# A change to a kernel

A Trainium2 kernel in raw Bass. Each change is traced through the code before it is run; then its result is given, and at the end why.

## The inputs

From the reference program:

~~~python
kernel_name = 'mk_perceiver_d2_seqx_r8_5d47d2'
~~~

The reference program's inputs, by name, type and shape:

~~~text
x: float32 [2, 128, 256]
ctx_2048: float32 [2, 2048, 256]
itok_BxS_0_1023: int32 [2, 128]
L0_xattn_W_kvc: float32 [256, 64]
L0_xattn_W_dq: float32 [256, 96]
L0_xattn_W_uq: float32 [96, 2048]
L0_xattn_W_qr: float32 [96, 1024]
L0_xattn_W_uk: float32 [64, 2048]
L0_xattn_W_kr: float32 [64, 64]
L0_xattn_W_uv: float32 [64, 2048]
L0_xattn_W_o: float32 [2048, 256]
L0_attn_W_in: float32 [1024, 256]
L0_attn_conv_w: float32 [512, 4]
L0_attn_conv_b: float32 [512]
L0_attn_W_x: float32 [160, 512]
L0_attn_W_dt: float32 [512, 128]
L0_attn_b_dt: float32 [512]
L0_attn_A_log: float32 [512, 16]
L0_attn_Dp: float32 [512]
L0_attn_W_out: float32 [256, 512]
L0_ffn_W1: float32 [1024, 256]
L0_ffn_W2: float32 [256, 1024]
L1_xattn_Wq: float32 [256, 256]
L1_xattn_bq: float32 [256]
L1_xattn_Wkv: float32 [256, 512]
L1_xattn_bkv: float32 [512]
L1_xattn_Wp: float32 [256, 256]
L1_xattn_bp: float32 [256]
L1_attn_weight_qkv: float32 [768, 256]
L1_attn_weight_out: float32 [256, 256]
L1_ffn_router_weight: float32 [8, 256]
L1_ffn_sh_gate: float32 [1024, 256]
L1_ffn_sh_up: float32 [1024, 256]
L1_ffn_sh_down: float32 [256, 1024]
L1_ffn_r_gate: float32 [128, 256]
L1_ffn_r_up: float32 [128, 256]
L1_ffn_r_down: float32 [256, 128]
~~~

## The kernel

This version passes the check below. Parts that the changes do not touch are left out, as marked.

~~~python
from contextlib import ExitStack
import concourse.bass as bass
from concourse import mybir
ALU = mybir.AluOpType
ACT = mybir.ActivationFunctionType
AX = mybir.AxisListType
F32 = mybir.dt.float32
BF16 = mybir.dt.bfloat16
F16 = mybir.dt.float16
U8 = mybir.dt.uint8
I32 = mybir.dt.int32
P = 128
B, L, D = 2, 128, 256
T = B * L
CH = D // P
NKEY = 2048
KEYS = B * NKEY
# ... lines 18 to 20 left out
H = 16
HD, KVC, QC, R = 128, 64, 96, 64
LOOKBACK = 8
WIN = LOOKBACK + 1
GQ = P // H
NG = T // GQ
GB = NG // B
GK = GQ * WIN
GK1 = GK + 1
MLA_SCALE = float((HD + R) ** -0.5)
# ... lines 31 to 35 left out
HW = D // H
PAIRS = H // 2
PR = 2 * 3 * HW
CK = 512
CT = CK // P
NC = KEYS // CK
KT = KEYS // P
QMAX = 127.0
# ... lines 44 to 50 stand in the diff
W3 = 2 * (CH * D + D) + CH * 3 * D + CH * D + 2 * CH * (FF + P) + (FT + 1) * D + CH * E
ARENA = 40400
KV_LINKS = 3
# ... lines 54 to 59 stand in the diff
    def __call__(self, ins):
# ... lines 61 to 67 stand in the diff
        def sem(name):
            return ctx.enter_context(nc.semaphore(name))
        def dram(name, shape, dt):
            return nc.dram_tensor(name, shape, dt).ap()
        ps = ctx.enter_context(nc.psum_tensor("ps", [P, 8, 512], F32))
        cst = sb("cst", [P, CST])
        ident, qcos, qsin = cst[:, 0:128], cst[:, 128:256], cst[:, 256:384]
        ones, negdiag, jidx = cst[:, 384:512], cst[:, 512:520], cst[:, 520:529]
# ... lines 76 to 84 left out
        w1 = sb("w1", [P, W1])
        vrow = sb("vrow", [P, PAIRS, KT * 2 * HW], F16)
        arena = sb("arena", [P, ARENA])
        at = [0]
        def phase(start=0):
            at[0] = start
        def take(shape, dt=F32, rows=P):
            n = 1
            for s in shape:
                n *= s
            words = n if dt in (F32, I32) else (n + 1) // 2 if dt in (BF16, F16) else n // 4
            a = arena[0:rows, at[0]:at[0] + words]
            at[0] += words
            assert at[0] <= ARENA, (at[0], ARENA)
            if dt != F32:
                a = a.bitcast(dt)
            if len(shape) > 1:
                names = "abcd"[:len(shape)]
# ... lines 103 to 120 stand in the diff
        w_o = take([H, D])
        w_vo = take([PAIRS, D])
        g_at = at[0]
        grow = take([B, WIN * D])
        r_at = at[0]
        rrow = take([B, WIN * 2 * R])
        gT_at = at[0]
        gT = take([CH, WIN, P])
        krow = take([B, WIN, 2 * KVC])
        kcat = take([B, WIN, P])
        qT = take([NG, H, GQ])
        q_cT = take([T])
        rq = take([2, 2, 2, T])
        rk = take([2, 2, 3, R])
# ... lines 135 to 142 left out
        kid = take([NG, WIN])
        ge = take([NG, WIN])
# ... lines 145 to 148 left out
        mT = take([B * CH])
        phase(g_at)
        pT = take([NG, P])
        phase(r_at)
# ... lines 153 to 162 stand in the diff
            taken[0] += n
            return w1[:, taken[0] - n:taken[0]]
        w_in = part(CH * 2 * DI).rearrange("p (c n) -> p c n", c=CH)
# ... lines 166 to 173 left out
        assert taken[0] == W1
        phase()
# ... lines 176 to 181 left out
        bcT = take([T], rows=2 * DS)
# ... lines 183 to 190 left out
        w2_at = at[0]
        w2 = take([W2])
        cx = take([CT, D])
        cT = take([CH, CK])
        kmx = take([CT * H])
        ksc = take([CT * H])
        krs = take([CT * H])
        vq_at = at[0]
        kb = take([CT, D])
        tq = take([CT * H, HW])
        kq = take([CT * H, HW])
        r1 = take([CT * H, HW])
        k3 = take([CT, H, 3, HW], BF16)
        ktc = take([PAIRS, CK], BF16, rows=PR)
# ... lines 205 to 208 left out
        phase(vq_at)
        vqb = take([CH, KEYS], BF16)
        w_f1 = w2[:, 0:CH * FF].rearrange("p (c n) -> p c n", c=CH)
        w_f2 = w2[:, CH * FF:CH * FF + FT * D].rearrange("p (c n) -> p c n", c=FT)
        phase()
        hq = take([FT, T])
        aT = take([FT, T])
        assert at[0] <= w2_at
        phase()
        kqs = take([2, KEYS + 2 * T], BF16, rows=PR)
# ... lines 219 to 223 left out
        oall = take([PAIRS, 4, HW])
        zall = take([PAIRS, 4])
# ... lines 226 to 231 left out
        tail_at = at[0]
        qz = take([PAIRS, 2, T], BF16, rows=PR)
        sqa = take([PAIRS, 8])
        hmask = take([2], rows=PR)
# ... lines 236 to 240 left out
        phase(tail_at)
        onrm = take([B, D])
        rz = take([PAIRS * 4])
# ... lines 244 to 261 left out
        w3_at = max(at[0], tail_at + 3100)
        phase(w3_at)
# ... lines 264 to 267 left out
        w3a = at[0] - w3_at
# ... lines 269 to 271 left out
        w_su = take([CH, FF + P])
        w_sd = take([FT + 1, D])
        w_rt = take([CH, E])
# ... lines 275 to 294 stand in the diff
        mla_done = sem("mla_done")
        ld_w2 = sem("ld_w2")
        cx_tr = sem("cx_tr")
# ... lines 298 to 314 left out
        st_out = sem("st_out")
        half = sem("half")
        ln_var = sem("ln_var")
# ... lines 318 to 324 stand in the diff
        krs_ready = sem("krs_ready")
        tq_ready = sem("tq_ready")
        k_int = sem("k_int")
# ... lines 328 to 331 left out
        mx_ready = sem("mx_ready")
        mx_scaled = sem("mx_scaled")
        nb_ready = sem("nb_ready")
# ... lines 335 to 353 stand in the diff
        xz_sb = sem("xz_sb")
        aneg_ready = sem("aneg_ready")
        conv = sem("conv")
# ... lines 357 to 385 left out
        te_ready = sem("te_ready")
        moe_gu = sem("moe_gu")
        moe_h = sem("moe_h")
# ... lines 389 to 400 stand in the diff
        xc_ready = sem("xc_ready")
        skip = sem("skip")
        kb_sb = sem("kb_sb")
# ... lines 404 to 416 left out
        kt_scr = dram("kt_scr", (PR, PAIRS, KEYS), BF16)
        kv_scr = dram("kv_scr", (T, WIN, KVC), F32)
        bc_scr = dram("bc_scr", (DS, 2, T), F32)
        def bank(k, at_, n, row=0, rows=P):
            return ps[row:row + rows, k, at_:at_ + n]
        block = ctx.enter_context(nc.Block())
        @block.sync
        def _(sp):
            sp.dma_start(seg_i[:, :], seg_d).then_inc(ld_seg, 16)
            sp.dma_start(xres[:, :, :], x_d).then_inc(ld_x, 16)
# ... lines 427 to 448 stand in the diff
            sp.dma_start(bc_scr.rearrange("s a t -> a s t"), bcT[0:2 * DS, :]).then_inc(st_bc, 16)
            sp.wait_ge(st_bc, 16)
            sp.wait_ge(mla_done, 1)
            sp.dma_start(w2[:, :], w2_d).then_inc(ld_w2, 16)
            with sp.Fori(0, NC) as i:
                key0, states = sp.snap(i * CK), [sp.snap(2 * i + s) for s in range(2)]
                sp.wait_ge(cx_tr, i + 1)
                sp.dma_start(cx[:, :, :], ctx_d[bass.ds(key0, CK), :].rearrange("(p t) d -> p t d", t=CT)).then_inc(ld_cx, 16)
# ... lines 457 to 465 left out
            sp.wait_ge(kt_stored, 16 * NC + 16)
            sp.dma_start(w3[:, 0:w3a], w3_d[:, 0:w3a]).then_inc(ld_w3a, 16)
            sp.dma_start(w3[:, w3a:W3], w3_d[:, w3a:W3]).then_inc(ld_w3b, 16)
# ... lines 469 to 474 left out
            def pair_values(it, kk, n):
                sp.dma_start(sqs[:, kk, :], sqa[:, bass.ds(n, 1), :].rearrange("q o n -> q (o n)")).then_inc(ld_sqs[kk], 16)
                sp.dma_start(vss[:, kk, :], vrow[:, bass.ds(n, 1), :].rearrange("k o n -> k (o n)")).then_inc(ld_vss[kk], 16)
# ... lines 478 to 488 left out
            sp.dma_start(out_d, xres[:, :, :]).then_inc(st_out, 16)
            sp.wait_ge(st_out, 16)
        @block.gpsimd
        def _(pool):
            pool.memset(neghalf[:, :], -0.5).then_inc(half, 1)
            pool.wait_ge(half, 1)
# ... lines 495 to 499 left out
            for b in range(B):
                pool.indirect_dma_start(grow[:, b, :], None, ctx_d, bass.IndirectOffsetOnAxis(ap=idx[:, b:b + 1], axis=0))\
                    .then_inc(got_rows[b], 16)
# ... lines 503 to 508 stand in the diff
                pool.wait_ge(ld_b[s], 16 * i + 16)
                pool.wait_ge(h_ready, 2 * i + s + 1)
                pool.tensor_tensor(dbx[:, s], u[:, :, :], bc[:, s, 0, :].unsqueeze(1).broadcast_to([P, ET, T]), ALU.mult)\
# ... lines 512 to 514 left out
            wide = [P, CT * H, HW]
            def scaled(i):
                pool.wait_ge(krs_ready, i + 1)
                pool.tensor_tensor(tq[:, :, :], kb.rearrange("p t (h d) -> p (t h) d", h=H),
                                   krs.unsqueeze(2).broadcast_to(wide), ALU.mult).then_inc(tq_ready, 1)
            def quantised(i):
                pool.wait_ge(k_int, i + 1)
                pool.tensor_tensor(kq[:, :, :], tq[:, :, :], ksc.unsqueeze(2).broadcast_to(wide), ALU.mult).then_inc(kq_ready, 1)
# ... lines 523 to 525 left out
            with pool.Fori(0, NC - 1) as i:
# ... lines 527 to 530 left out
            quantised(NC - 1)
            root(2)
            root(3)
            pool.wait_ge(pe_step, FF_OUT)
            pool.memset(hmask[0:PR, :], 1.0).then_inc(hmask_set, 1)
            pool.wait_ge(hmask_set, 1)
            pool.affine_select(out=hmask[0:PR, 0:1], in_=hmask[0:PR, 0:1], compare_op=ALU.is_ge, fill=0.0, base=PR // 2 - 1,
                               pattern=[[0, 1]], channel_multiplier=-1).then_inc(hmask_set, 1)
            pool.affine_select(out=hmask[0:PR, 1:2], in_=hmask[0:PR, 1:2], compare_op=ALU.is_ge, fill=0.0, base=-(PR // 2),
# ... lines 540 to 560 left out
        def _(act):
            link = Chain(act, act_chain)
            def columns(k):
                act.wait_ge(ln_tr, k + 1)
# ... lines 565 to 570 stand in the diff
                               bank(n, 0, 512, 0, QC).rearrange("p (h k) -> p h k", h=8), ACT.Copy).then_inc(wabs_sb, 1)
# ... lines 572 to 599 stand in the diff
                    act.activation(krow[:, b, 3 * f:3 * f + 3, 0:KVC],
                                   bank(6 + n % 2, 0, 3 * P).rearrange("p (j k) -> p j k", j=3)[:, :, 0:KVC], ACT.Copy)\
                       .then_inc(kc_sb, 1)
            for n in range(6):
# ... lines 604 to 619 stand in the diff
                               .rearrange("p (g r) -> p g r", g=4), ACT.Copy).then_inc(pt_sb, 1)
            columns(1)
            for m in range(4):
                act.wait_ge(xz, m + 1)
                if m < 2:
                    act.activation(xpad[:, 2 * m:2 * m + 2, :, DC - 1:LP], bank(m, 0, 512)
                                   .rearrange("p (t b l) -> p t b l", t=2, b=B), ACT.Copy).then_inc(xz_sb, 1)
                else:
                    act.activation(zT[:, (m - 2) * 512:(m - 1) * 512], bank(m, 0, 512), ACT.Copy).then_inc(xz_sb, 1)
            act.wait_ge(ld_w1, 16)
            link(act.activation(aneg[:, :, :], a_log, ACT.Exp))
            act.activation(aneg[:, :, :], aneg[:, :, :], ACT.Copy, scale=-1.0).then_inc(aneg_ready, 1)
            act.wait_ge(conv, 1)
            act.activation(th[:, :], acc.rearrange("p t n -> p (t n)"), ACT.Tanh, scale=0.5).then_inc(xc_tanh, 1)
            act.wait_ge(pe_step, DBC)
            act.activation(dtT[:, :], bank(4, 0, T), ACT.Copy).then_inc(dt_sb, 1)
            act.activation(bcT[0:2 * DS, :], bank(4, T, T, 0, 2 * DS), ACT.Copy).then_inc(dt_sb, 1)
            act.wait_ge(dlin_ps, 1)
            link(act.activation(th[:, :], acc.rearrange("p t n -> p (t n)"), ACT.Abs))
            link(act.activation(th[:, :], th[:, :], ACT.Exp, scale=-1.0))
# ... lines 640 to 642 left out
            def decay(i, s):
                act.wait_ge(h_ready, 2 * i + s + 1)
                for t in range(ET):
                    ins = act.activation(dA[:, s, t, :].rearrange("p (b l) -> p b l", b=B)[:, :, 1:L],
                                         delta[:, t, :].rearrange("p (b l) -> p b l", b=B)[:, :, 1:L], ACT.Exp,
                                         scale=aneg[:, t, bass.ds(2 * i + s, 1)])
# ... lines 649 to 652 left out
            def context_columns(i):
                act.wait_ge(cx_tr, i + 2)
                act.wait_ge(v_ps, 2 * i + 2)
                for c in range(CH):
                    act.activation(cT[:, c, :], bank(c, 0, CK), ACT.Copy).then_inc(cT_sb, 1)
# ... lines 658 to 662 left out
            def first_part(i):
                act.wait_ge(kq_ready, i + 2)
                act.wait_ge(ktc_tr, 4 * i + 1)
                act.activation(k3.rearrange("k t h a d -> k (t h) a d")[:, :, 0, :], kq[:, :, :], ACT.Copy).then_inc(k_hi, 1)
            def second_part(i):
                act.wait_ge(r1_ready, i + 1)
                act.activation(k3.rearrange("k t h a d -> k (t h) a d")[:, :, 1, :], r1[:, :, :], ACT.Copy).then_inc(k_hi, 1)
            def key_columns(i):
                for n in (0, 2):
# ... lines 672 to 674 left out
                    act.activation(ktc[:, 2 * n:2 * n + 2, :].rearrange("p a k -> p (a k)"),
                                   bank(4 + n % 2, 0, 512, 0, PR).bitcast(BF16), ACT.Copy).then_inc(ktc_sb[0], 1)
# ... lines 677 to 684 left out
            with act.Fori(0, NC - 1) as i:
# ... lines 686 to 693 left out
            first_part(NC - 1)
            second_part(NC - 1)
            key_columns(NC - 1)
            keys_out(NC - 1)
            act.wait_ge(vsc_ready, 1)
            for m in range(CH):
                act.activation(vT[:, m, :], vT[:, m, :], ACT.Identity, bias=cst[:, 529:530], scale=vrs[:, m:m + 1]).then_inc(v_round, 1)
            act.activation(th[:, :], zT[:, :], ACT.Tanh, scale=0.5).then_inc(z_tanh, 1)
# ... lines 702 to 713 left out
            def probabilities(it, j, half):
# ... lines 715 to 723 left out
                act.activation(out8[:, :, :, :, 0], s_sb[:, j % 2, keys].rearrange("q (n a w) -> q n a w", a=2, w=P), ACT.Exp,
                               bias=nb[:, j % 2:j % 2 + 1], scale=sqs[:, kk, j % 4:j % 4 + 1],
                               accum_out=zs[:, kk, half, j % 4:j % 4 + 1]).then_inc(p_ready, 1)
# ... lines 727 to 740 left out
            for half in range(2):
                probabilities(0, 0, half)
# ... lines 743 to 748 left out
            act.wait_ge(pe_step, ON_TR)
            for c in range(CH):
                act.activation(onT[:, c, :], bank(4, c * T, T), ACT.Copy, scale=vsc[:, c:c + 1]).then_inc(on_cols, 1)
            columns(4)
            act.wait_ge(pe_step, QKV)
            act.activation(q1[:, :], bank(2, 0, D), ACT.Copy, scale=HW ** -0.5).then_inc(q1_sb, 1)
            act.activation(orow[:, 0, :], bank(0, D, D), ACT.Copy).then_inc(oa_rows, 1)
# ... lines 756 to 758 left out
            act.activation(oaT.rearrange("p c t -> p (c t)"), bank(3, 0, 512), ACT.Copy).then_inc(oa_cols, 1)
# ... lines 760 to 762 left out
            for m in range(FT + 1):
# ... lines 764 to 766 left out
                act.activation(tg[:, m % 2, :], bank(m % 4, 0, T), ACT.Tanh, scale=0.5).then_inc(moe_t, 1)
        @block.vector
        def _(dve):
# ... lines 770 to 788 left out
            link(dve.tensor_scalar(base[:, :], segf[:, :], float(-LOOKBACK), float(NKEY - WIN), ALU.add, ALU.min))
            link(dve.tensor_scalar(base[:, :], base[:, :], 0.0, None, ALU.max))
            dve.tensor_copy(idx[:, B:2 * B], base[:, :])
            for b in range(B):
                ins = dve.tensor_scalar(idx[:, b:b + 1], base[:, b:b + 1], float(b * NKEY), None, ALU.add)
# ... lines 794 to 798 left out
            link(dve.tensor_scalar(baseg[:, :], low[:, :], float(NKEY - WIN), 0.0, ALU.min, ALU.max))
            wide = [P, NG, WIN]
            link(dve.tensor_tensor(kid, baseg.unsqueeze(2).broadcast_to(wide), jidx.unsqueeze(1).broadcast_to(wide), ALU.add))
            link(dve.tensor_tensor(ge, kid, low.unsqueeze(2).broadcast_to(wide), ALU.is_ge))
            link(dve.tensor_tensor(kid, kid, segh.unsqueeze(2).broadcast_to(wide), ALU.is_le))
# ... lines 804 to 807 left out
            full = [P, NG, WIN, GQ]
            link(dve.tensor_tensor(mask[:, :, 0:GK].rearrange("p g (j i) -> p g j i", j=WIN),
                                   ge.unsqueeze(3).broadcast_to(full),
                                   negdiag.unsqueeze(1).unsqueeze(1).broadcast_to(full), ALU.add))
            dve.tensor_copy(sc[:, :, GK:GK1], mask[:, :, GK:GK1])
            for p in range(PAIRS):
                dve.wait_ge(qpair, p + 1)
                four = [R, 2, B, L]
                cosb = qcos[R:2 * R, :].unsqueeze(1).unsqueeze(1).broadcast_to(four)
                sinb = qsin[R:2 * R, :].unsqueeze(1).unsqueeze(1).broadcast_to(four)
                r = rq[R:2 * R, p % 2]
                if p >= 2:
                    dve.wait_ge(qr_sb, p - 1)
# ... lines 821 to 830 stand in the diff
                    dve.wait_ge(got_rope[b], 16)
                dve.wait_ge(kc_sb, n + 1)
                if n >= 2:
                    dve.wait_ge(kr_sb, n - 1)
                r = rk[:, n % 2]
                raw = bank(6 + n % 2, 0, 3 * P).rearrange("p (j k) -> p j k", j=3)[:, :, KVC:2 * KVC]
                cs_ = rrow[:, b, :].rearrange("p (j k) -> p j k", j=WIN)[:, 3 * f:3 * f + 3, :]
                dve.tensor_tensor(r[:, 0], raw, cs_[:, :, 0:R], ALU.mult)
                dve.tensor_tensor(r[:, 1, :, 0:R // 2], raw[:, :, R // 2:R], cs_[:, :, R:R + R // 2], ALU.mult)
                ins = dve.tensor_tensor(r[:, 1, :, R // 2:R], raw[:, :, 0:R // 2], cs_[:, :, R + R // 2:2 * R], ALU.mult)
                ins.then_inc(kr_ps, 1)
                dve.wait_ge(kr_ps, n + 1)
                dve.tensor_tensor(krow[:, b, 3 * f:3 * f + 3, KVC:2 * KVC], r[:, 0], r[:, 1], ALU.add).then_inc(kr_sb, 1)
            for n in range(8):
# ... lines 845 to 847 left out
                if n % 4 == 3:
                    b = n // 4
                    s = sc[:, b * GB:(b + 1) * GB, :]
                    dve.wait_ge(sc_ps, n + 1)
# ... lines 852 to 861 stand in the diff
                link(dve.tensor_reduce(m, s, AX.X, ALU.add))
                link(dve.reciprocal(m, m))
                dve.tensor_tensor(s, s, m.unsqueeze(2).broadcast_to([P, GB, GK1]), ALU.mult).then_inc(probs, 1)
            for n in range(4):
                dve.wait_ge(pv0, n + 1)
                dve.tensor_copy(oT.rearrange("k p (g i) -> k g p i", i=GQ)[:, 8 * n:8 * n + 8],
                                bank(4 + n % 2, 0, 512).rearrange("k (g p i) -> k g p i", g=8, p=PAIRS)).then_inc(ot_sb, 1)
            dve.wait_ge(pe_step, MLA_OUT)
# ... lines 870 to 875 left out
            dve.wait_ge(ld_w1, 16)
# ... lines 877 to 895 left out
            dve.wait_ge(pe_step, DLIN)
# ... lines 897 to 912 left out
            def state(i, s):
# ... lines 914 to 920 left out
                dve.tensor_tensor(hc[:, s], hst[:, s, :].rearrange("p (t n) -> p t n", t=ET),
                                  bc[:, s, 1, :].unsqueeze(1).broadcast_to([P, ET, T]), ALU.mult).then_inc(hc_made, 1)
            k3v = k3.rearrange("k t h a d -> k (t h) a d")
            def scale_of(i):
                dve.wait_ge(kq_ready, i + 1)
                for n in range(2):
                    dve.wait_ge(k_ps, 2 * i + n + 1)
                    dve.tensor_tensor(kb[:, 2 * n:2 * n + 2, :], bank(2 + n, 0, 512).rearrange("p (t d) -> p t d", t=2),
                                      b_k.unsqueeze(1).broadcast_to([P, 2, D]), ALU.add).then_inc(kb_sb, 1)
# ... lines 930 to 971 left out
            dve.wait_ge(v_sb, 2 * NC + 2)
# ... lines 973 to 975 left out
            dve.wait_ge(pe_step, Y_DONE)
# ... lines 977 to 986 left out
            dve.wait_ge(pe_step, MIX_OUT)
# ... lines 988 to 997 left out
            dve.wait_ge(pe_step, FF_OUT)
# ... lines 999 to 1001 left out
            dve.wait_ge(pe_step, Q_PS)
# ... lines 1003 to 1016 left out
            dve.wait_ge(pe_step, Q_TR)
# ... lines 1018 to 1067 left out
            dve.wait_ge(o_read, 2 + PAIRS)
            link(dve.reciprocal(rz[:, :], zall.rearrange("q p u -> q (p u)")))
            for b in range(B):
                ins = dve.tensor_tensor(onrm[:, b, :].rearrange("q (p o d) -> q p o d", p=PAIRS, o=2),
                                        oall.rearrange("q p (o b) d -> q b p o d", b=B)[:, b],
                                        rz.rearrange("q (p o b) -> q b p o", o=2, b=B)[:, b].unsqueeze(3)
                                        .broadcast_to([P, PAIRS, 2, HW]), ALU.mult)
            ins.then_inc(on_rows, 1)
            dve.wait_ge(pe_step, X_OUT)
# ... lines 1077 to 1084 left out
            dve.tensor_tensor(s2[:, :, :], s2[:, :, :], m2.unsqueeze(1).broadcast_to([P, 2, H]), ALU.subtract).then_inc(e2_arg, 1)
# ... lines 1086 to 1088 left out
            link(dve.tensor_tensor(e2[:, :, :], e2[:, :, :], z2.unsqueeze(1).broadcast_to([P, 2, H]), ALU.mult))
            for m in range(2):
                ins = dve.tensor_tensor(pv2[:, m, :].rearrange("p (h d) -> p h d", d=HW),
                                        bank(m, D, D).rearrange("p (h d) -> p h d", d=HW),
                                        e2[:, m, :].unsqueeze(2).broadcast_to([P, H, HW]), ALU.mult)
# ... lines 1094 to 1103 left out
            dve.tensor_tensor(te[:, :, :], top[:, :, 0:2], top[:, :, 0:1].broadcast_to([P, B, 2]), ALU.subtract).then_inc(te_arg, 1)
# ... lines 1105 to 1107 left out
            link(dve.tensor_tensor(te[:, :, :], te[:, :, :], tz.unsqueeze(2).broadcast_to([P, B, 2]), ALU.mult))
# ... lines 1109 to 1122 left out
        def _(pe):
            def columns(k):
                pe.wait_ge(ln_rows, 2 * (k + 1))
                for c in range(CH):
                    for b in range(B):
                        mm = pe.transpose(bank(7, c * T + b * L, P), xn[:, b, c * P:(c + 1) * P], ident)
# ... lines 1129 to 1131 left out
            for h in range(H):
                pe.matmul(bank(h // 8, (h % 8) * KVC, KVC, 0, QC), w_uqT[:, h, :], w_ukT[:, h, :], start=True, stop=True)
            for c in range(CH):
# ... lines 1135 to 1183 stand in the diff
                    for j in range(3):
                        for c in range(CH):
                            mm = pe.matmul(bank(6 + n % 2, j * P, P), gT[:, c, 3 * f + j, :], w_kcat[:, c, :],
                                           start=(c == 0), stop=(c == CH - 1))
                    mm.then_inc(kpr, 1)
            for n in range(6):
                b, f = n // 3, n % 3
                pe.wait_ge(kc_sb, n + 1)
                pe.wait_ge(kr_sb, n + 1)
                pe.wait_ge(gt_sb, 10) if n < 2 else pe.wait_ge(kt_sb, n - 1)
# ... lines 1194 to 1205 stand in the diff
                pe.wait_ge(kt_sb, 3 if n < 4 else 6)
                if n >= 2:
                    pe.wait_ge(sc_ps, n - 1)
                for i in range(4):
                    g = 4 * n + i
                    q, b = g * GQ, g // GB
# ... lines 1212 to 1233 stand in the diff
                    mm = pe.transpose(bank(2 + n % 2, i * P, P, 0, GK1), sc[:, 4 * n + i, :], ident)
                mm.then_inc(pt_tr, 1)
# ... lines 1236 to 1242 stand in the diff
                        pr = pT[0:GK1, g, :].rearrange("k (p o i) -> k o p i", o=2, i=GQ)[:, o]
                        mm = pe.matmul(bank(4 + n % 2, i * 64, 64, o * KVC, KVC), kvg[0:GK1, g, :], pr, start=True, stop=True)
                mm.then_inc(pv0, 1)
            pe.wait_ge(ot_sb, 4)
            pe.wait_ge(wvo_sb, 4)
            for b in range(B):
                for p in range(PAIRS):
                    mm = pe.matmul(bank(0, b * D, D), oT[:, p, b * L:(b + 1) * L], w_vo[:, p, :],
                                   start=(p == 0), stop=(p == PAIRS - 1))
            mm.then_inc(pe_step, 1)
            columns(1)
            pe.wait_ge(ld_w1, 16)
# ... lines 1255 to 1273 left out
            for n in range(2):
                pe.matmul(bank(6 + n, 0, 512), ident, acc.rearrange("p t n -> p (t n)")[:, n * 512:(n + 1) * 512],
# ... lines 1276 to 1278 left out
            def state(i, s):
                pe.wait_ge(hc_made, 2 * i + s + 3)
                for n in range(2):
                    mm = pe.matmul(bank(6 + n, 0, 512), ident, hc[:, s].rearrange("p t n -> p (t n)")[:, n * 512:(n + 1) * 512],
# ... lines 1283 to 1288 left out
            def turned(i):
                pe.wait_ge(ld_cx, 16 * i + 16)
                pe.wait_ge(v_sb, 2 * i + 2)
                for t in range(CT):
                    for c in range(CH):
                        mm = pe.transpose(bank(c, t * P, P), cx[:, t, c * P:(c + 1) * P], ident)
                mm.then_inc(cx_tr, 1)
            def keys(i):
                pe.wait_ge(cT_sb, 2 * i + 2)
                pe.wait_ge(kb_sb, 2 * i + 2)
                for t in range(CT):
# ... lines 1300 to 1309 left out
            def key_columns(i, half):
                pe.wait_ge(k3_ready, i + 1)
                for n in (2 * half, 2 * half + 1):
                    pe.wait_ge(ktc_sb[n % 2], 2 * i + n // 2 + 1)
                    for o in range(2):
                        p = 2 * n + o
                        for t in range(CT):
                            dst = bank(4 + n % 2, 0, 512, 0, PR).bitcast(BF16)[:, (o * CT + t) * P:(o * CT + t + 1) * P]
# ... lines 1318 to 1337 left out
            for n in range(8):
# ... lines 1339 to 1342 left out
                else:
                    pe.wait_ge(v_sb, 2 * NC + 2)
# ... lines 1345 to 1349 left out
            pe.wait_ge(kb_sb, 2 * NC + 2)
# ... lines 1351 to 1465 left out
            for c in range(CH):
                for b in range(B):
                    mm = pe.transpose(bank(3, c * T + b * L, P), orow[:, b, c * P:(c + 1) * P], ident)
# ... lines 1469 to 1502 left out
def constants():
    import numpy as np
    half = R // 2
    inv = (1.0 / 10000.0 ** (np.arange(half, dtype=np.float32) / np.float32(half))).astype(np.float32)
    ang = np.arange(NKEY, dtype=np.float32)[:, None] * inv
    cos, sin = np.cos(ang).astype(np.float32), np.sin(ang).astype(np.float32)
    rope = np.concatenate([cos, cos, -sin, sin], 1)
    cst = np.zeros((P, CST), np.float32)
    cst[:, 0:128] = np.eye(P)
    cst[R:, 128:256] = rope[:L, 0:R].T
    cst[R:, 256:384] = rope[:L, R:].T
    cst[:, 384:512] = 1.0
    cst[:, 512:520] = np.where(np.arange(P)[:, None] % GQ == np.arange(GQ), 0.0, NEG)
    cst[:, 520:529] = np.arange(WIN)
    cst[:, 529] = MAGIC
    return cst, rope
def kernel(**inputs):
    import numpy as np
    import concourse.bacc as bacc
    from concourse.bass_utils import run_bass_kernel_spmd
    a = {k: np.asarray(v) for k, v in inputs.items()}
    def rows(w, n=P):
        return w.reshape(-1, n, w.shape[-1]).transpose(1, 0, 2).reshape(n, -1)
    def full(w):
        out = np.zeros((P, w.shape[1]), w.dtype)
        out[:w.shape[0]] = w
# ... lines 1529 to 1550 stand in the diff
        rows(a["L0_attn_W_in"].T), rows(a["L0_attn_W_x"].T), a["L0_attn_W_dt"].T, rows(a["L0_attn_W_out"].T),
        rows(a["L0_attn_conv_w"]), rows(a["L0_attn_conv_b"][:, None]), rows(a["L0_attn_b_dt"][:, None]),
        rows(a["L0_attn_Dp"][:, None]), rows(a["L0_attn_A_log"]), rows(a["L1_xattn_Wkv"]),
        over(a["L1_xattn_bkv"][:D]), rows(a["L1_xattn_bkv"][D:, None]),
    ], 1)
    w2 = np.concatenate([rows(a["L0_ffn_W1"].T), rows(a["L0_ffn_W2"].T)], 1)
    def beside(s, r):
        return np.concatenate([rows(s).reshape(P, CH, -1), rows(r).reshape(P, CH, -1)], 2).reshape(P, -1)
    w3 = np.concatenate([
        rows(a["L1_xattn_Wq"]), over(a["L1_xattn_bq"]), rows(a["L1_xattn_Wp"]), over(a["L1_xattn_bp"]),
        rows(a["L1_attn_weight_qkv"].T), rows(a["L1_attn_weight_out"].T),
        beside(a["L1_ffn_sh_gate"].T, a["L1_ffn_r_gate"].T), beside(a["L1_ffn_sh_up"].T, a["L1_ffn_r_up"].T),
        rows(a["L1_ffn_sh_down"].T), rows(a["L1_ffn_r_down"].T), rows(a["L1_ffn_router_weight"].T),
    ], 1)
    seg = a["itok_BxS_0_1023"].reshape(NG, GQ)
    cst, rope = constants()
    arrays = {
        "x": a["x"].transpose(1, 0, 2),
# ... lines 1569 to 1575 stand in the diff
    args = [nc.dram_tensor(k, v.shape, mybir.dt.from_np(v.dtype), kind="ExternalInput").ap() for k, v in arrays.items()]
    out = nc.dram_tensor("out", (P, B, D), F32, kind="ExternalOutput").ap()
    perceiver_kernel(nc, *args, out)
    r = run_bass_kernel_spmd(nc, [arrays], core_ids=[0])
    return np.asarray(r.results[0]["out"]).transpose(1, 0, 2)
~~~

## The check

Each version is built for the chip and then run in the instruction-level simulator with its race detector on. The run must end, and the outputs must be finite and agree with the reference within bounds. A version can fail by a data race, a semaphore race, a deadlock, NaN or inf, wrong values, a read of memory that it has not written, or a refusal by the build. The simulator fills memory that was never written with NaN and refuses most reads of bytes that still belong to an earlier tile.

## Change 1, to the kernel above

~~~diff
--- before.py
+++ after.py
@@ -44,7 +44,8 @@
 LN255 = 5.541263545158426
 E = 8
 CST = 530
-W0A = CH * QC + H * QC + H * KVC + H * 2 * R + H * R + CH * 2 * R + D + R
+W0A = H * QC + H * KVC + D + R
+W0Q = CH * QC + CH * 2 * R + H * R
 W0B = H * KVC + H * D
 W1 = CH * 2 * DI + ET * (DR + 2 * DS) + DI + ET * D + ET * (DC + 3 + DS) + CH * 2 * D + D + CH
 W2 = CH * FF + FT * D
@@ -54,6 +55,9 @@
 UNITS = B * H
 def unit(it, j):
     return it + j // 8, j % 8
+def adds(c):
+    per = NC // B
+    return c // per * (per - 1) + max(c % per, 1)
 class Chain:
     def __init__(self, engine, semaphore):
         self.engine, self.semaphore, self.n, self.off = engine, semaphore, 0, 0
@@ -61,7 +65,7 @@
         self.n += 1
         ins.then_inc(self.semaphore, 1)
         self.engine.wait_ge(self.semaphore, self.off + self.n)
-def perceiver_kernel(nc, x_d, seg_d, segrep_d, ctx_d, rope_d, cst_d, w0a_d, w0b_d, w1_d, w2_d, w3_d, out_d):
+def perceiver_kernel(nc, x_d, seg_d, segrep_d, ctx_d, rope_d, cst_d, w0a_d, w0q_d, w0b_d, w1_d, w2_d, w3_d, out_d):
     with ExitStack() as ctx:
         def sb(name, shape, dt=F32):
             return ctx.enter_context(nc.sbuf_tensor(name, shape, dt))
@@ -103,18 +107,20 @@
                 a = a.rearrange(f"p ({' '.join(names)}) -> p {' '.join(names)}",
                                 **{k: s for k, s in zip(names[1:], shape[1:])})
             return a
+        early = vrow.rearrange("k p n -> k (p n)").bitcast(F32)
+        csums = early[:, 0:B * CT * D].rearrange("k (b t d) -> k b t d", b=B, t=CT)
+        w0q = early[:, B * CT * D:B * CT * D + W0Q]
+        w_dq = w0q[:, 0:CH * QC].rearrange("p (c n) -> p c n", c=CH)
+        w_kcat = w0q[:, CH * QC:CH * (QC + 2 * R)].rearrange("p (c n) -> p c n", c=CH)
+        w_qr = w0q[:, CH * (QC + 2 * R):W0Q].rearrange("p (h n) -> p h n", h=H)
         phase()
-        w0a = take([W0A])
-        at[0] = 0
-        w_dq = take([CH, QC])
         w_uqT = take([H, QC])
         w_ukT = take([H, KVC])
+        w_kvcT = take([D])
+        w_kr = take([R])
+        w0a = arena[:, 0:W0A]
         w_qall = take([H, 2 * R])
         w_qrs = take([H, R])
-        w_kcat = take([CH, 2 * R])
-        w_kvcT = take([D])
-        w_kr = take([R])
-        assert at[0] == W0A
         w0b = take([W0B])
         at[0] -= W0B
         w_uvT = take([H, KVC])
@@ -153,10 +159,9 @@
         oT = take([PAIRS, T])
         phase(gT_at)
         kvg = take([NG, KVC])
-        phase(CH * QC)
+        phase()
         cs = take([2, CT, D])
-        msum = take([B, D], rows=1)
-        phase(CH * QC)
+        phase()
         kvm = take([NG, KVC], rows=1)
         taken = [0]
         def part(n):
@@ -275,20 +280,22 @@
         assert at[0] == w3_at + W3, (at[0] - w3_at, W3)
         w3 = arena[:, w3_at:w3_at + W3]
         pe_step = sem("pe_step")
-        (WABS, WVO, QLAT, MTR, MLAT, MLA_OUT, DBC, DLIN, Y_DONE, MIX_OUT, FF_OUT, Q_PS, Q_TR, ON_TR, X_OUT,
+        (WABS, QLAT, WVO, MTR, MLAT, MLA_OUT, DBC, DLIN, Y_DONE, MIX_OUT, FF_OUT, Q_PS, Q_TR, ON_TR, X_OUT,
          QKV, OA_TR, SA_OUT, LOGITS) = range(1, 20)
         ld_seg = sem("ld_seg")
         ld_x = sem("ld_x")
         ld_cst = sem("ld_cst")
         ld_segg = sem("ld_segg")
         ld_w0a = sem("ld_w0a")
-        ld_w0b = sem("ld_w0b")
+        ld_w0q = sem("ld_w0q")
         csum = sem("csum")
         ld_cs = [sem(f"ld_cs{k}") for k in range(2)]
-        ld_w1 = sem("ld_w1")
+        got_rope = [sem(f"got_rope{k}") for k in range(2)]
+        ld_w0b = sem("ld_w0b")
         kc_sb = sem("kc_sb")
         st_kv = sem("st_kv")
         ld_kvg = sem("ld_kvg")
+        ld_w1 = sem("ld_w1")
         kvm_ready = sem("kvm_ready")
         dt_sb = sem("dt_sb")
         st_bc = sem("st_bc")
@@ -318,7 +325,8 @@
         ln_rstd = sem("ln_rstd")
         idx_ready = sem("idx_ready")
         got_rows = [sem(f"got_rows{k}") for k in range(2)]
-        got_rope = [sem(f"got_rope{k}") for k in range(2)]
+        rq_ready = sem("rq_ready")
+        qr_sb = sem("qr_sb")
         u_ready = sem("u_ready")
         h_ready = sem("h_ready")
         kq_ready = sem("kq_ready")
@@ -335,19 +343,20 @@
         ln_tr = sem("ln_tr")
         ln_cols = sem("ln_cols")
         identb_ready = sem("identb_ready")
+        wq_made = sem("wq_made")
         wabs_sb = sem("wabs_sb")
-        wvo_sb = sem("wvo_sb")
         qlat_sb = sem("qlat_sb")
-        qpair = sem("qpair")
-        qa_sb = sem("qa_sb")
         kpr = sem("kpr")
         gt_tr = sem("gt_tr")
         gt_sb = sem("gt_sb")
+        qpair = sem("qpair")
+        qa_sb = sem("qa_sb")
         kt_tr = sem("kt_tr")
         kt_sb = sem("kt_sb")
-        mtr_sb = sem("mtr_sb")
+        wvo_sb = sem("wvo_sb")
         sc_ready = sem("sc_ready")
         sc_exp = sem("sc_exp")
+        mtr_sb = sem("mtr_sb")
         pt_tr = sem("pt_tr")
         pt_sb = sem("pt_sb")
         xz = sem("xz")
@@ -389,12 +398,10 @@
         moe_t = sem("moe_t")
         dve_chain = sem("dve_chain")
         ln_rows = sem("ln_rows")
-        qr_sb = sem("qr_sb")
         kr_sb = sem("kr_sb")
         kr_ps = sem("kr_ps")
         scored = sem("scored")
         sc_ps = sem("sc_ps")
-        msum_sb = sem("msum_sb")
         probs = sem("probs")
         pv0 = sem("pv0")
         ot_sb = sem("ot_sb")
@@ -427,22 +434,29 @@
             sp.dma_start(cst[:, :], cst_d).then_inc(ld_cst, 16)
             sp.dma_start(segg_i[:, :], segrep_d).then_inc(ld_segg, 16)
             sp.dma_start(w0a[:, :], w0a_d).then_inc(ld_w0a, 16)
-            sp.dma_start(w0b[:, :], w0b_d).then_inc(ld_w0b, 16)
-            sp.wait_ge(pe_step, WABS)
-            for c in range(NC):
+            sp.dma_start(w0q[:, :], w0q_d).then_inc(ld_w0q, 16)
+            def chunk(c):
                 if c >= 2:
-                    sp.wait_ge(csum, c - 1)
+                    sp.wait_ge(csum, adds(c - 2))
                 sp.dma_start(cs[:, c % 2], ctx_d[c * CK:(c + 1) * CK, :].rearrange("(p t) d -> p t d", t=CT))\
                   .then_inc(ld_cs[c % 2], 16)
-                if c == 1:
-                    sp.dma_start(w1[:, :], w1_d).then_inc(ld_w1, 16)
+            sp.wait_ge(pe_step, WABS)
+            sp.wait_ge(got_rope[1], 16)
+            chunk(0)
+            chunk(1)
+            sp.dma_start(w0b[:, :], w0b_d).then_inc(ld_w0b, 16)
             for b in range(B):
                 sp.wait_ge(kc_sb, 3 * b + 3)
                 sp.dma_start(kv_scr[b * L:(b + 1) * L, :, :], krow[:, b, :, 0:KVC]).then_inc(st_kv, 16)
+                chunk(2 * b + 2)
+                chunk(2 * b + 3)
             sp.wait_ge(st_kv, 32)
             for j in range(WIN):
                 sp.dma_start(kvg[j * GQ:(j + 1) * GQ, :, :], kv_scr[:, j, :].rearrange("(g i) k -> i g k", i=GQ))\
                   .then_inc(ld_kvg, 16)
+            chunk(6)
+            chunk(7)
+            sp.dma_start(w1[:, :], w1_d).then_inc(ld_w1, 16)
             sp.wait_ge(kvm_ready, 1)
             sp.dma_start(kvg[GK:GK1, :, :], kvm[:, :, :]).then_inc(ld_kvg, 16)
             sp.wait_ge(dt_sb, 2)
@@ -503,6 +517,19 @@
             for b in range(B):
                 pool.indirect_dma_start(rrow[:, b, :], None, rope_d, bass.IndirectOffsetOnAxis(ap=idx[:, B + b:B + b + 1], axis=0))\
                     .then_inc(got_rope[b], 16)
+            for p in range(PAIRS):
+                pool.wait_ge(rq_ready, p + 1)
+                r = rq[R:2 * R, p % 2]
+                pool.tensor_tensor(qT[R:2 * R, :, 2 * p:2 * p + 2, :], r[:, 0].rearrange("p o (g i) -> p g o i", i=GQ),
+                                   r[:, 1].rearrange("p o (g i) -> p g o i", i=GQ), ALU.add).then_inc(qr_sb, 1)
+            for c in range(NC):
+                b, k = c * B // NC, c % (NC // B)
+                pool.wait_ge(ld_cs[c % 2], 16 * (c // 2 + 1))
+                if k == 0:
+                    continue
+                if k > 1:
+                    pool.wait_ge(csum, adds(c) - 1)
+                pool.tensor_tensor(csums[:, b], cs[:, 0] if k == 1 else csums[:, b], cs[:, c % 2], ALU.add).then_inc(csum, 1)
             root(1)
             pool.wait_ge(u_ready, 1)
             def input_of(i, s):
@@ -565,6 +592,12 @@
                 act.activation(xnT.rearrange("p c t -> p (c t)"), bank(7, 0, 512), ACT.Copy).then_inc(ln_cols, 1)
             act.wait_ge(ld_cst, 16)
             act.activation(identb[:, :], ident, ACT.Copy).then_inc(identb_ready, 1)
+            act.wait_ge(ld_w0q, 16)
+            act.activation(w_qall[0:QC, :, KVC:2 * KVC], w_qr[0:QC, :, :], ACT.Copy).then_inc(wq_made, 1)
+            half = R // 2
+            for k in range(2):
+                act.activation(w_qrs[0:QC, :, k * half:(k + 1) * half], w_qr[0:QC, :, (1 - k) * half:(2 - k) * half], ACT.Copy)\
+                   .then_inc(wq_made, 1)
             act.wait_ge(pe_step, WABS)
             for n in range(2):
                 act.activation(w_qall[0:QC, 8 * n:8 * n + 8, 0:KVC],
@@ -572,28 +605,27 @@
             act.activation(w_kcat[:, :, KVC:2 * KVC], bank(2, 0, CH * R).rearrange("p (c r) -> p c r", c=CH), ACT.Copy)\
                .then_inc(wabs_sb, 1)
             columns(0)
-            act.wait_ge(pe_step, WVO)
-            for n in range(4):
-                act.activation(w_vo[:, 2 * n:2 * n + 2, :], bank(3 + n, 0, 512).rearrange("p (a n) -> p a n", a=2), ACT.Copy)\
-                   .then_inc(wvo_sb, 1)
             act.wait_ge(pe_step, QLAT)
             act.activation(q_cT[0:QC, :], bank(7, 0, T, 0, QC), ACT.Copy).then_inc(qlat_sb, 1)
+            def window_columns(b, f):
+                if b == 1 and f == 0:
+                    act.wait_ge(kpr, 3)
+                act.wait_ge(gt_tr, 5 * b + f + 1)
+                nj = 2 if f < 4 else 1
+                act.activation(gT.rearrange("p c j q -> p j c q")[:, 2 * f:2 * f + nj],
+                               bank(4 + (5 * b + f) % 2, 0, nj * 2 * P).rearrange("p (j c q) -> p j c q", j=nj, c=CH), ACT.Copy)\
+                   .then_inc(gt_sb, 1)
             for p in range(PAIRS):
                 act.wait_ge(qpair, p + 1)
                 act.activation(qT[0:KVC, :, 2 * p:2 * p + 2, :],
                                bank(p % 2, 0, 512, 0, KVC).rearrange("p (o g i) -> p g o i", o=2, i=GQ),
                                ACT.Copy).then_inc(qa_sb, 1)
-            fill = 0
+                if p >= 3:
+                    window_columns(0, p - 3)
             for b in range(B):
                 if b == 1:
-                    act.wait_ge(kpr, 3)
-                flat = gT.rearrange("p c j q -> p j c q")
-                for f in range(5):
-                    act.wait_ge(gt_tr, fill + 1)
-                    nj = 2 if f < 4 else 1
-                    act.activation(flat[:, 2 * f:2 * f + nj], bank(4 + fill % 2, 0, nj * 2 * P)
-                                   .rearrange("p (j c q) -> p j c q", j=nj, c=CH), ACT.Copy).then_inc(gt_sb, 1)
-                    fill += 1
+                    for f in range(5):
+                        window_columns(1, f)
                 for f in range(3):
                     n = 3 * b + f
                     act.wait_ge(kpr, n + 1)
@@ -604,16 +636,20 @@
                 act.wait_ge(kt_tr, n + 1)
                 act.activation(kcat[:, n // 3, 3 * (n % 3):3 * (n % 3) + 3, :],
                                bank(4 + n % 2, 0, 3 * P).rearrange("p (j k) -> p j k", j=3), ACT.Copy).then_inc(kt_sb, 1)
-            act.wait_ge(pe_step, MTR)
-            act.activation(mT[:, :], bank(6, 8, B * CH), ACT.Copy, scale=1.0 / NKEY).then_inc(mtr_sb, 1)
-            act.wait_ge(pe_step, MLAT)
-            act.activation(kvm.rearrange("p (b g) k -> p b g k", b=B),
-                           bank(6, 64, B * KVC, 0, 1).rearrange("p (b k) -> p b k", b=B).unsqueeze(2)
-                           .broadcast_to([1, B, GB, KVC]), ACT.Copy).then_inc(kvm_ready, 1)
+            act.wait_ge(pe_step, WVO)
+            for n in range(4):
+                act.activation(w_vo[:, 2 * n:2 * n + 2, :], bank(3 + n, 0, 512).rearrange("p (a n) -> p a n", a=2), ACT.Copy)\
+                   .then_inc(wvo_sb, 1)
             for b in range(B):
                 act.wait_ge(sc_ready, b + 1)
                 act.activation(sc[:, b * GB:(b + 1) * GB, :], sc[:, b * GB:(b + 1) * GB, :], ACT.Exp, scale=MLA_SCALE)\
                    .then_inc(sc_exp, 1)
+            act.wait_ge(pe_step, MTR)
+            act.activation(mT[:, :], bank(7, 8, B * CH), ACT.Copy, scale=1.0 / NKEY).then_inc(mtr_sb, 1)
+            act.wait_ge(pe_step, MLAT)
+            act.activation(kvm.rearrange("p (b g) k -> p b g k", b=B),
+                           bank(7, 64, B * KVC, 0, 1).rearrange("p (b k) -> p b k", b=B).unsqueeze(2)
+                           .broadcast_to([1, B, GB, KVC]), ACT.Copy).then_inc(kvm_ready, 1)
             for n in range(8):
                 act.wait_ge(pt_tr, n + 1)
                 act.activation(pT[0:GK1, 4 * n:4 * n + 4, :], bank(2 + n % 2, 0, 512, 0, GK1)
@@ -821,10 +857,8 @@
                 split = "p (o b l) -> p o b l"
                 dve.tensor_tensor(r[:, 0].rearrange("p o (b l) -> p o b l", b=B),
                                   bank(p % 2, 0, 512, R, R).rearrange(split, o=2, b=B), cosb, ALU.mult)
-                link(dve.tensor_tensor(r[:, 1].rearrange("p o (b l) -> p o b l", b=B),
-                                       bank(2 + p % 2, 0, 512, R, R).rearrange(split, o=2, b=B), sinb, ALU.mult))
-                dve.tensor_tensor(qT[R:2 * R, :, 2 * p:2 * p + 2, :], r[:, 0].rearrange("p o (g i) -> p g o i", i=GQ),
-                                  r[:, 1].rearrange("p o (g i) -> p g o i", i=GQ), ALU.add).then_inc(qr_sb, 1)
+                dve.tensor_tensor(r[:, 1].rearrange("p o (b l) -> p o b l", b=B),
+                                  bank(2 + p % 2, 0, 512, R, R).rearrange(split, o=2, b=B), sinb, ALU.mult).then_inc(rq_ready, 1)
             for n in range(6):
                 b, f = n // 3, n % 3
                 if f == 0:
@@ -852,10 +886,6 @@
                     link(dve.tensor_reduce(mx[:, b * GB:(b + 1) * GB], s, AX.X, ALU.max))
                     dve.tensor_tensor(s, s, mx[:, b * GB:(b + 1) * GB].unsqueeze(2).broadcast_to([P, GB, GK1]), ALU.subtract)\
                        .then_inc(sc_ready, 1)
-            for b in range(B):
-                dve.wait_ge(csum, 4 * b + 4)
-                link(dve.tensor_copy(msum[0:1, b, :], bank(6 + b, 0, D, 0, 1)))
-                dve.tensor_tensor(msum[0:1, b, :], bank(6 + b, D, D, 0, 1), msum[0:1, b, :], ALU.add).then_inc(msum_sb, 1)
             for b in range(B):
                 s, m = sc[:, b * GB:(b + 1) * GB, :], mx[:, b * GB:(b + 1) * GB]
                 dve.wait_ge(sc_exp, b + 1)
@@ -1135,49 +1165,44 @@
                 mm = pe.matmul(bank(2, c * R, R), w_kvcT[0:KVC, c * P:(c + 1) * P], w_kr[0:KVC, :], start=True, stop=True)
             mm.then_inc(pe_step, 1)
             columns(0)
-            pe.wait_ge(ld_w0b, 16)
-            for p in range(PAIRS):
-                for o in range(2):
-                    mm = pe.matmul(bank(3 + p // 2, (p % 2) * D, D, o * KVC, KVC), w_uvT[:, 2 * p + o, :], w_o[:, 2 * p + o, :],
-                                   start=True, stop=True)
-            mm.then_inc(pe_step, 1)
+            pe.wait_ge(ld_w0q, 16)
             pe.wait_ge(ln_cols, 1)
             for c in range(CH):
                 mm = pe.matmul(bank(7, 0, T, 0, QC), w_dq[:, c, :], xnT[:, c, :], start=(c == 0), stop=(c == CH - 1))
             mm.then_inc(pe_step, 1)
+            def window_columns(b, f):
+                if f == 0:
+                    pe.wait_ge(got_rows[b], 16)
+                n = 5 * b + f
+                if n >= 2:
+                    pe.wait_ge(gt_sb, n - 1)
+                for j in range(2 * f, min(2 * f + 2, WIN)):
+                    for c in range(CH):
+                        mm = pe.transpose(bank(4 + n % 2, ((j % 2) * CH + c) * P, P), grow[:, b, j * D + c * P:j * D + (c + 1) * P],
+                                          ident)
+                mm.then_inc(gt_tr, 1)
             pe.wait_ge(qlat_sb, 1)
+            pe.wait_ge(wq_made, 3)
             pe.wait_ge(wabs_sb, 3)
             for p in range(PAIRS):
                 if p >= 2:
                     pe.wait_ge(qa_sb, p - 1)
-                    pe.wait_ge(qr_sb, p - 1)
-                else:
-                    pe.wait_ge(wvo_sb, 1)
+                    pe.wait_ge(rq_ready, p - 1)
                 for o in range(2):
                     pe.matmul(bank(p % 2, o * T, T), w_qall[0:QC, 2 * p + o, :], q_cT[0:QC, :], start=True, stop=True)
                 for o in range(2):
                     mm = pe.matmul(bank(2 + p % 2, o * T, T, R, R), w_qrs[0:QC, 2 * p + o, :], q_cT[0:QC, :],
                                    start=True, stop=True)
                 mm.then_inc(qpair, 1)
-            fill = 0
-            for b in range(B):
-                pe.wait_ge(got_rows[b], 16)
-                for n in range(CH * WIN):
-                    if n % 4 == 0:
-                        if fill == 0:
-                            pe.wait_ge(wvo_sb, 4)
-                        if fill >= 2:
-                            pe.wait_ge(gt_sb, fill - 1)
-                    j, c = n // CH, n % CH
-                    mm = pe.transpose(bank(4 + fill % 2, (n % 4) * P, P), grow[:, b, j * D + c * P:j * D + (c + 1) * P], ident)
-                    if n % 4 == 3 or n == CH * WIN - 1:
-                        mm.then_inc(gt_tr, 1)
-                        fill += 1
+                if p >= 3:
+                    window_columns(0, p - 3)
+            for b in range(B):
+                if b == 1:
+                    for f in range(5):
+                        window_columns(1, f)
+                pe.wait_ge(gt_sb, 5 * b + 5)
                 for f in range(3):
-                    pe.wait_ge(gt_sb, fill)
                     n = 3 * b + f
-                    if n == 0:
-                        pe.wait_ge(qlat_sb, 1)
                     if n >= 2:
                         pe.wait_ge(kc_sb, n - 1)
                         pe.wait_ge(kr_ps, n - 1)
@@ -1194,12 +1219,6 @@
                 for j in range(3):
                     mm = pe.transpose(bank(4 + n % 2, j * P, P), krow[:, b, 3 * f + j, :], ident)
                 mm.then_inc(kt_tr, 1)
-            for c in range(NC):
-                pe.wait_ge(ld_cs[c % 2], 16 * (c // 2 + 1))
-                for t in range(CT // 2):
-                    mm = pe.matmul(bank(6 + c // 4, 0, 512, 0, 1), ones[:, 0:1], cs[:, c % 2, 2 * t:2 * t + 2, :],
-                                   start=(c % 4 == 0 and t == 0), stop=(c % 4 == 3 and t == CT // 2 - 1))
-                mm.then_inc(csum, 1)
             pe.wait_ge(qa_sb, PAIRS)
             pe.wait_ge(qr_sb, PAIRS)
             for n in range(8):
@@ -1212,22 +1231,31 @@
                     mm = pe.matmul(bank(n % 2, i * GK, GK), qT[:, g].rearrange("k h i -> k (h i)"), kcat[:, b, :, q % L:q % L + GQ],
                                    start=True, stop=True)
                 mm.then_inc(scored, 1)
-            pe.wait_ge(msum_sb, B)
+            pe.wait_ge(ld_w0b, 16)
+            pe.wait_ge(kt_sb, 6)
+            pe.wait_ge(kr_ps, 6)
+            for p in range(PAIRS):
+                for o in range(2):
+                    mm = pe.matmul(bank(3 + p // 2, (p % 2) * D, D, o * KVC, KVC), w_uvT[:, 2 * p + o, :], w_o[:, 2 * p + o, :],
+                                   start=True, stop=True)
+            mm.then_inc(pe_step, 1)
+            pe.wait_ge(csum, adds(NC - 1))
             for b in range(B):
                 for c in range(CH):
-                    mm = pe.matmul(bank(6, 8 + CH * b + c, 1), msum[0:1, b, c * P:(c + 1) * P], ones[0:1, 0:1],
-                                   start=True, stop=True)
+                    for t in range(CT):
+                        mm = pe.matmul(bank(7, 8 + CH * b + c, 1), csums[:, b, t, c * P:(c + 1) * P], ones[:, 0:1],
+                                       start=(t == 0), stop=(t == CT - 1))
             mm.then_inc(pe_step, 1)
             pe.wait_ge(mtr_sb, 1)
             for b in range(B):
                 for c in range(CH):
-                    mm = pe.matmul(bank(6, 64 + KVC * b, KVC, 0, 1), mT[:, CH * b + c:CH * b + c + 1], w_kcat[:, c, 0:KVC],
+                    mm = pe.matmul(bank(7, 64 + KVC * b, KVC, 0, 1), mT[:, CH * b + c:CH * b + c + 1], w_kcat[:, c, 0:KVC],
                                    start=(c == 0), stop=(c == CH - 1))
             mm.then_inc(pe_step, 1)
             for n in range(8):
                 pe.wait_ge(probs, 1 if n < 4 else 2)
                 if n < 2:
-                    pe.wait_ge(qr_sb, PAIRS)
+                    pe.wait_ge(wvo_sb, 4)
                 else:
                     pe.wait_ge(pt_sb, n - 1)
                 for i in range(4):
@@ -1236,7 +1264,8 @@
             pe.wait_ge(ld_kvg, 16 * (WIN + 1))
             for n in range(4):
                 pe.wait_ge(pt_sb, 2 * n + 2)
-                pe.wait_ge(kt_sb, 6) if n < 2 else pe.wait_ge(ot_sb, n - 1)
+                if n >= 2:
+                    pe.wait_ge(ot_sb, n - 1)
                 for i in range(8):
                     g = 8 * n + i
                     for o in range(2):
@@ -1529,22 +1558,21 @@
         return out
     def over(v):
         return np.broadcast_to(v, (P, v.shape[-1]))
-    def swap(w):
-        return np.concatenate([w[..., R // 2:], w[..., :R // 2]], -1)
     uq = a["L0_xattn_W_uq"].reshape(QC, H, HD)
     uk = a["L0_xattn_W_uk"].reshape(KVC, H, HD)
     uv = a["L0_xattn_W_uv"].reshape(KVC, H, HD)
     qr = a["L0_xattn_W_qr"].reshape(QC, H, R)
     kvc = rows(a["L0_xattn_W_kvc"]).reshape(P, CH, KVC)
     w0a = np.concatenate([
-        rows(a["L0_xattn_W_dq"]),
         uq.transpose(2, 1, 0).reshape(P, -1),
         uk.transpose(2, 1, 0).reshape(P, -1),
-        full(np.concatenate([np.zeros_like(qr), qr], 2).reshape(QC, -1)),
-        full(swap(qr).reshape(QC, -1)),
-        np.concatenate([kvc, np.zeros_like(kvc)], 2).reshape(P, -1),
         full(a["L0_xattn_W_kvc"].T),
         full(a["L0_xattn_W_kr"]),
+    ], 1)
+    w0q = np.concatenate([
+        rows(a["L0_xattn_W_dq"]),
+        np.concatenate([kvc, np.zeros_like(kvc)], 2).reshape(P, -1),
+        full(qr.reshape(QC, -1)),
     ], 1)
     w0b = np.concatenate([uv.transpose(2, 1, 0).reshape(P, -1), rows(a["L0_xattn_W_o"])], 1)
     w1 = np.concatenate([
@@ -1569,7 +1597,7 @@
         "seg": a["itok_BxS_0_1023"].T,
         "segg": np.broadcast_to(seg.T[None], (H, GQ, NG)).reshape(P, NG),
         "context": a["ctx_2048"].reshape(KEYS, D),
-        "rope": rope, "cst": cst, "w0a": w0a, "w0b": w0b, "w1": w1, "w2": w2, "w3": w3,
+        "rope": rope, "cst": cst, "w0a": w0a, "w0q": w0q, "w0b": w0b, "w1": w1, "w2": w2, "w3": w3,
     }
     arrays = {f"in_{k}": np.ascontiguousarray(v) for k, v in arrays.items()}
     nc = bacc.Bacc("TRN2", target_bir_lowering=False, num_devices=1)
~~~

### Trace

1. Hunks in order.
- Constants: `W0A` shrinks, `W0Q` is new. `adds(c)` and the argument `w0q_d` are new.
- Layout: `early`, `csums`, `w0q` (with `w_dq`, `w_kcat`, `w_qr`) are views of `vrow`. The arena starts with `w_uqT, w_ukT, w_kvcT, w_kr`, then `w_qall, w_qrs`. `cs` and `kvm` start at 0, and `msum` goes.
- Semaphores: `WVO` moves behind `QLAT`. `ld_w0q`, `rq_ready`, `wq_made` are new, `msum_sb` goes, the rest are reordered.
- sync: `chunk(c)` is spread out; the `w0b` and `w1` loads move.
- gpsimd: takes the `qT` add (`qr_sb`) and the chunk sums (`csum`).
- scalar: builds `w_qall` and `w_qrs`, interleaves window columns with pairs, moves the `w_vo` copies and `mT`/`kvm` (bank 7).
- vector: `rq_ready` on the second product; `msum` goes.
- tensor: WVO moves behind the scores, MTR/MLAT go to bank 7, windows interleave, several waits change.
- Host: `w0a` is split and `swap` goes.

2. Arena and views. `w_uqT` 1536, `w_ukT` 1024, `w_kvcT` 256, `w_kr` 64 give 2880, which equals the new `W0A`. `w_qall` ends at 4928, `w_qrs` at 5952, w0b (5120) at 11072, `w_vo` at 13120, which is 448 words lower than before. `vrow` holds 8 * 1024 fp16 = 4096 words. `csums` takes 0..2048 and `w0q` takes 2048..3520 (192+256+1024 = 1472), so it fits. Host order dq, kcat, qr matches slices 0:192, 192:448, 448:1472. `w0a` order uq, uk, kvcT, kr matches the takes.

3. Is `vrow` used by anything else that early? Its printed consumer is `pair_values`, in the late attention. Its writers are in left-out lines, but the values it holds come from the key loop, which follows `mla_done`. The last early reader is MLAT, before MLA_OUT. No printed line conflicts.

4. `w_qall` contents. `w_qall[0:QC, :, KVC:2 * KVC]` comes from `w_qr`, and the first half comes from banks 0 and 1. `w_qrs` for k=0 puts source 32:64 at 0:32, and for k=1 puts 0:32 at 32:64, which is the old `swap`. These copies give three `wq_made` increments and PE has `pe.wait_ge(wq_made, 3)`. The copy into `w_kcat[:, :, KVC:2 * KVC]` follows `act.wait_ge(ld_w0q, 16)`, so it cannot be overwritten by the load. The local `half` in the scalar body was already local through `for half in range(2)`, so no semaphore name is newly lost.

5. Does `cs` at 0..2048 overwrite live weights? It covers `w_uqT` and part of `w_ukT`. SP waits `pe_step` WABS, whose increment is on a later matmul than the last one reading them; matmuls complete in program order per the Trainium skill's TensorE page. Closed. `w0b` lands in 5952..11072, away from `w_qrs`.

6. `adds` by hand, per = 4: c=0..7 gives 1,1,2,3,4,4,5,6. Pool adds at c=1,2,3,5,6,7, six in total.
- Chunk 2 (slot 0) waits 1: the c=1 add read both slots.
- Chunk 3 (slot 1) waits 1. Chunk 4 (slot 0) waits 2, the c=2 add. Chunk 5 (slot 1) waits 3, the c=3 add.
- Chunks 6 and 7 wait 4: the c=5 add read both slots.
For `k == 1`, `cs[:, 0]` is chunk 0 or chunk 4, right both times. Chained adds wait 1, 2, 4, 5, each the previous add.

7. Can two loads on one `ld_cs` fill one wait? Chunk 4 is issued after csum 2, which follows pool's `ld_cs[0]` wait of 32. Chunk 6 is issued after csum 4, which follows the wait of 48. On `ld_cs[1]`, chunks 3, 5, 7 follow csum 1, 3, 4, each after the earlier load was waited for. One load per semaphore is in flight, so the DMA page's shared-semaphore warning does not apply.

8. Deadlock through SP? Chunks 2 and 3 come after `kc_sb` 3, needing only gathers, pairs and kpr, none of which needs csum. Pool reaches csum after eight `rq_ready`, supplied by vector from `qpair`. Chunk 4 needs the c=2 add, whose chunk is already issued; chunk 6 needs the c=5 add, with chunks 4 and 5 issued. `got_rope[1]` is gathered by pool before any new wait. `kvm_ready` is waited for after chunk 7 is issued. No cycle.

9. The `rq` handover. Vector writes `r[:, 0]`, then `r[:, 1]` with `rq_ready`. Does one increment cover both? VectorE's queue is strict FIFO per the Trainium skill's PSUM page, and the later op carries the increment. Pool waits p+1. Slot reuse at p=2 waits `qr_sb` 1, at p=7 waits 6, that is pair 5 in the same slot. Both pool inputs start at partition 64 and no operand is in PSUM, so the op is legal. PE waits `qr_sb` 8 before scoring.

10. Pair banks. PE at p waits `qa_sb` and `rq_ready` at p-1; for p=7 both are 6, so pair 5's reads of banks 1 and 3 are done. The first pairs touch banks 0 to 3, whose earlier reads close with `wabs_sb` 3.

11. Windows, banks 4/5. Window n waits `gt_sb` n-1, so window n-2 in the same bank is read. At p=5, f=2 needs `gt_sb` 1, made by scalar at p=3. At b=1, n=5 waits 4 and n=9 waits 8. Scalar's window 5 waits kpr 3 before overwriting `gT`; PE gave kpr 3 before window 5. f=4 has one j: 256 columns on both sides. kpr waits `gt_sb` 5, then 10. Bank 7 for n=1 is free by `qlat_sb`.

12. WVO in banks 3 to 6. Bank 3: vector's last read is covered by `qr_sb` 8, which follows `rq_ready` 8. Banks 4/5: `kt_sb` 6. Bank 6: scalar reads precede `kt_sb`, vector reads are covered by `kr_ps` 6. PE increments now go WABS 1, QLAT 2, WVO 3, MTR 4, MLAT 5, as numbered.

13. MTR in bank 7. kpr n=5 was there; the same waits cover it. `csums` [128,128] against `ones` [128,1] gives [128,1] sums over keys, four t accumulated per column, groups one after another, so `start` clears no open group. MLAT follows `mtr_sb`. `kvm` overlays `cs`, but is written after MLAT, hence after csum 6 and every chunk read. The `kvm` read of bank 7 precedes `ld_kvg` 160 and so `columns(1)`.

14. Later banks. pt transposes use banks 2 and 3: n<2 waits `wvo_sb` 4, and pv in banks 4 and 5 follows that wait. Scalar order WVO, sc_exp, MTR, MLAT against PE order scores, WVO, MTR, MLAT, pt has no cycle: `sc_ready` needs only scores, and vector no longer waits for csum there.

15. Remaining doubts are build details: the widening `.bitcast(F32)` of a handle's rearrange, and two more semaphores net; no printed line refuses them. The riskiest access is the WVO write over banks 3 to 6 after the vector reads moved to `rq_ready`; `pe.wait_ge(qr_sb, PAIRS)` with `pe.wait_ge(kr_ps, 6)` closes it. No fault was found, so the forecast is a pass.

Verdict before the run: it passes the check (chance of passing: 86 in 100).

### Result

The version failed with a data race.

~~~text
RaceCondition: Serialization hazard (Pool instruction with Q7 core 4 reading SBUF partitions 64-79 then Pool instruction with Q7 core 0 reading SBUF partitions 64-79): the earlier instruction completes at semaphore $150 >= 16 and engine Pool has only waited for $150 >= 0 when the current instruction issues; two Q7 cores both reading, or both writing, the same 16 SBUF partitions at the same time can corrupt data and hang the Pool engine (seen on trn2 hardware). Make the Pool engine wait for the earlier instruction's completion before it issues the current one.
Earlier instruction:
I-261 :  PL DMACopy out=[dt.float32@arena_set+13120:[[40400, 128], [1, 2304]]] in=[dt.float32@in_context_set:[[256, 4096], [1, 256]], dt.int32@arena_set+34150:[[40400, 128], [1, 1]], R[Pool_last_index_259]] queue=qPoolDynamic mode=Copy oob_is_err=True cce_op=AluOpType.bypass single_packet=False ant_dge_precooked=False  update:S[got_rows0]+=16
Current instruction:
I-272 :  PL TensorTensor wait:S[rq_ready]>=1 out=[dt.float32@arena_set+2612544:[[40400, 64], [128, 32], [1, 16]]] in=[dt.float32@arena_set+2616896:[[40400, 64], [8, 32], [256, 2], [1, 8]], dt.float32@arena_set+2617408:[[40400, 64], [8, 32], [256, 2], [1, 8]]] op=AluOpType.add  update:S[qr_sb]++1
~~~

## Why change 1 failed

Another version passed the same check. Against the failing version:

~~~diff
--- before.py
+++ after.py
@@ -517,11 +517,15 @@
             for b in range(B):
                 pool.indirect_dma_start(rrow[:, b, :], None, rope_d, bass.IndirectOffsetOnAxis(ap=idx[:, B + b:B + b + 1], axis=0))\
                     .then_inc(got_rope[b], 16)
+            for b in range(B):
+                pool.wait_ge(got_rows[b], 16)
+                pool.wait_ge(got_rope[b], 16)
             for p in range(PAIRS):
                 pool.wait_ge(rq_ready, p + 1)
                 r = rq[R:2 * R, p % 2]
                 pool.tensor_tensor(qT[R:2 * R, :, 2 * p:2 * p + 2, :], r[:, 0].rearrange("p o (g i) -> p g o i", i=GQ),
                                    r[:, 1].rearrange("p o (g i) -> p g o i", i=GQ), ALU.add).then_inc(qr_sb, 1)
+            pool.wait_ge(qr_sb, PAIRS)
             for c in range(NC):
                 b, k = c * B // NC, c % (NC // B)
                 pool.wait_ge(ld_cs[c % 2], 16 * (c // 2 + 1))
~~~

Change 1 puts compute that starts at partition 64 directly behind Pool's own DMAs; before it, `root(1)` stood there. `pool.indirect_dma_start(grow[:, b, :], ...)` (I-261, `got_rows0`) and the `rrow` gathers run on Pool. Next in the printed order comes `pool.wait_ge(rq_ready, p + 1)` and the `qT` add on partitions 64 to 127 (I-272). Nothing makes Pool itself wait for `got_rows[b]` or `got_rope[b]`. `rq_ready` is raised by vector after pair 0, which needs no gathered row, so it orders nothing. The add's operands start at partition 64, so Q7 core 0 reads 64-79. For the gather starting at partition 0, core 4 reads 64-79. The message calls two cores both reading, or both writing, the same 16 partitions a hazard unless Pool has waited for completion; here it had waited for `>= 0` of 16.

The added waits on `got_rows[b]` and `got_rope[b]` place all four gathers before the first add, a real cure. `pool.wait_ge(qr_sb, PAIRS)` separates the last start-64 add from the start-0 `csums` adds. That is the same hazard: in the failing version nothing makes Pool wait for the last `qr_sb` increment before the first sum. The rule comes from the message. The hazard is real on trn2, so a chip is exposed too; corruption or a hang is possible, not certain (chip not run).

The trace in hindsight. Step 9 went wrong: "Both pool inputs start at partition 64 and no operand is in PSUM, so the op is legal." It noted the very fact that decides the case, then checked only legality and data dependence. It assumed that start partition does not matter between neighbouring Pool instructions. The printed `pool.indirect_dma_start` lines just above, starting at partition 0 with no Pool wait for `got_rows[b]` or `got_rope[b]` between, showed the pair. Steps 6 and 8 missed the second boundary: after the last `qT` add, the start-0 `csums` adds wait only for `ld_cs` and `csum`. Pool's waits on `rq_ready` up to 8 do not imply `qr_sb` 8; the passing version adds that wait.

Step 8's remark that `got_rope[1]` is gathered before any new wait concerned deadlock only: `sp.wait_ge(got_rope[1], 16)` holds SP, not Pool. Step 15 named a PSUM write as riskiest, while no step looked at the neighbours of the instructions added on Pool.

To carry over. When compute is moved onto Pool at a nonzero start partition, compare it with the preceding and following Pool instructions, indirect DMAs included. Where the same 16 partitions are both read, or both written, by different Q7 cores, Pool itself needs a wait that covers the earlier one's completion, or an explicit drain; another engine's wait alone does not serve.
